# Attention half: pieces of the software-pipelined schedule moved, layer-norm work split into halves, bank assignment derived from the schedule

A Trainium2 kernel in raw Bass, reviewed for correctness before it was run.

## The reference

~~~python
import numpy as np
import jax
import jax.numpy as jnp
def _softmax(x, axis=-1):
    return jax.nn.softmax(x, axis=axis)
def _gelu(x):
    return jax.nn.gelu(x, approximate=True)
def _silu(x):
    return jax.nn.silu(x)
def _sigmoid(x):
    return jax.nn.sigmoid(x)
def _layernorm(x, axis=-1, eps=1e-05):
    m = jnp.mean(x, axis=axis, keepdims=True)
    v = jnp.var(x, axis=axis, keepdims=True)
    return (x - m) / jnp.sqrt(v + eps)
def _scatter_add(tgt, idx, src, axis=0):
    return tgt.at[idx].add(src)
def _segment_sum(src, seg, n):
    return jax.ops.segment_sum(src, seg, n)
kernel_name = 'mk_flamingo_gated_d1_seqx_r4_a04bdc'
def setup_inputs(seed: int=0):
    np.random.seed(seed)
    _w = jnp.asarray
    def _rec_inputs():
        import jax
        import jax.numpy as jnp
        _rk = jax.random.key(seed)
        x = -0.0002928 + 1 * jax.random.normal(jax.random.fold_in(_rk, 1), (16, 512, 256), jnp.float32)
        _lenS = 512 - jax.random.randint(jax.random.fold_in(_rk, 7), (16,), 0, max(1, 512 // 4) + 1, jnp.int32)
        _lenS2 = 1601 - jax.random.randint(jax.random.fold_in(_rk, 8), (16,), 0, max(1, 1601 // 4) + 1, jnp.int32)
        _ctx_1024P = jax.random.normal(jax.random.fold_in(_rk, 11), (16, 16, 256), jnp.float32)
        _ctx_1024c = jax.random.dirichlet(jax.random.fold_in(_rk, 511), 0.3 * jnp.ones((16,), jnp.float32), (16, 1601))
        _ctx_1024t = jnp.einsum('bsk,bkd->bsd', _ctx_1024c, _ctx_1024P)
        _ctx_1024t = _ctx_1024t * jax.lax.rsqrt(jnp.mean(jnp.square(_ctx_1024t)) + 1e-12) * 0.953939
        ctx_1024 = -0.000292821 + 1.00034 * (_ctx_1024t + 0.3 * jax.random.normal(jax.random.fold_in(_rk, 611), (16, 1601, 256), jnp.float32))
        _g = jax.random.normal(jax.random.fold_in(_rk, 9001), (2, 1), jnp.float32)
        _g = jnp.sign(_g) * jnp.maximum(jnp.abs(_g), 1.0) + (_g == 0) * 1.0
        g_xattn = _g[0]
        g_ffn = _g[1]
        return (x, ctx_1024, g_xattn, g_ffn)
    x, ctx_1024, g_xattn, g_ffn = _rec_inputs()
    def _L0_xattn_setup():
        import jax, jax.numpy as jnp
        import numpy as np
        HIDDEN = 256
        HEADS = 16
        HEAD_DIM = HIDDEN // HEADS
        SCALE = 1.0 / np.sqrt(HEAD_DIM).astype(np.float32)
        key = jax.random.key(seed)
        ks = jax.random.split(key, 8)
        b, t = (2, 512)
        x = jax.random.normal(ks[0], (b, t, HIDDEN), dtype=jnp.float32)
        context = x
        s = 0.02
        Wq = jax.random.normal(ks[1], (HIDDEN, HIDDEN), dtype=jnp.float32) * s
        Wk = jax.random.normal(ks[2], (HIDDEN, HIDDEN), dtype=jnp.float32) * s
        Wv = jax.random.normal(ks[3], (HIDDEN, HIDDEN), dtype=jnp.float32) * s
        Wo = jax.random.normal(ks[4], (HIDDEN, HIDDEN), dtype=jnp.float32) * s
        bo = jnp.zeros((HIDDEN,), dtype=jnp.float32)
        return {'x': x, 'context': context, 'Wq': Wq, 'Wk': Wk, 'Wv': Wv, 'Wo': Wo, 'bo': bo}
    _L0_xattn_all = _L0_xattn_setup()
    _L0_xattn_in = {k: v for k, v in _L0_xattn_all.items() if k in ('Wq', 'Wk', 'Wv', 'Wo', 'bo')}
    del _L0_xattn_all
    def _L0_ffn_setup():
        import jax, jax.numpy as jnp
        import numpy as np
        CAPACITY = 2
        B, S, D, E, I = (4, 1024, 256, 8, 1024)
        key = jax.random.key(seed)
        k0, k1, k2, k3, k4 = jax.random.split(key, 5)
        x = jax.random.normal(k0, (B, S, D), dtype=jnp.float32)
        gate_w = jax.random.normal(k1, (E, D), dtype=jnp.float32) * 0.006
        w_gate = jax.random.normal(k2, (E, I, D), dtype=jnp.float32) * (1.0 / np.sqrt(D))
        w_up = jax.random.normal(k3, (E, I, D), dtype=jnp.float32) * (1.0 / np.sqrt(D))
        w_down = jax.random.normal(k4, (E, D, I), dtype=jnp.float32) * (1.0 / np.sqrt(I))
        return {'x': x, 'gate_w': gate_w, 'w_gate': w_gate, 'w_up': w_up, 'w_down': w_down}
    _L0_ffn_all = _L0_ffn_setup()
    _L0_ffn_in = {k: v for k, v in _L0_ffn_all.items() if k in ('gate_w', 'w_gate', 'w_up', 'w_down')}
    del _L0_ffn_all
    return {'x': x, 'ctx_1024': ctx_1024, 'g_xattn': g_xattn, 'g_ffn': g_ffn, 'L0_xattn_Wq': _L0_xattn_in['Wq'], 'L0_xattn_Wk': _L0_xattn_in['Wk'], 'L0_xattn_Wv': _L0_xattn_in['Wv'], 'L0_xattn_Wo': _L0_xattn_in['Wo'], 'L0_xattn_bo': _L0_xattn_in['bo'], 'L0_ffn_gate_w': _L0_ffn_in['gate_w'], 'L0_ffn_w_gate': _L0_ffn_in['w_gate'], 'L0_ffn_w_up': _L0_ffn_in['w_up'], 'L0_ffn_w_down': _L0_ffn_in['w_down']}
def reference(x, ctx_1024, g_xattn, g_ffn, L0_xattn_Wq, L0_xattn_Wk, L0_xattn_Wv, L0_xattn_Wo, L0_xattn_bo, L0_ffn_gate_w, L0_ffn_w_gate, L0_ffn_w_up, L0_ffn_w_down):
    import jax
    import jax.numpy as jnp
    def _L0_xattn_ref(x, context, Wq, Wk, Wv, Wo, bo):
        import jax, jax.numpy as jnp
        import numpy as np
        HIDDEN = 256
        HEADS = 16
        HEAD_DIM = HIDDEN // HEADS
        SCALE = 1.0 / np.sqrt(HEAD_DIM).astype(np.float32)
        b, t, c = x.shape
        kv_t = context.shape[1]
        q = x @ Wq.T
        k = context @ Wk.T
        v = context @ Wv.T
        q = q.reshape(b, t, HEADS, HEAD_DIM).transpose(0, 2, 1, 3)
        k = k.reshape(b, kv_t, HEADS, HEAD_DIM).transpose(0, 2, 1, 3)
        v = v.reshape(b, kv_t, HEADS, HEAD_DIM).transpose(0, 2, 1, 3)
        scores = jnp.einsum('bhqd,bhkd->bhqk', q, k) * SCALE
        causal = jnp.tril(jnp.ones((t, kv_t), dtype=bool))
        scores = jnp.where(causal[None, None, :, :], scores, -jnp.inf)
        probs = jax.nn.softmax(scores, axis=-1)
        y = jnp.einsum('bhqk,bhkd->bhqd', probs, v)
        y = y.transpose(0, 2, 1, 3).reshape(b, t, c)
        return y @ Wo.T + bo
    def _L0_ffn_ref(x, gate_w, w_gate, w_up, w_down):
        import jax, jax.numpy as jnp
        import numpy as np
        CAPACITY = 2
        B, S, D = x.shape
        E = gate_w.shape[0]
        k = S // E * CAPACITY
        logits = jnp.einsum('bsd,ed->bse', x, gate_w)
        affinity = jax.nn.softmax(logits, axis=-1)
        affinity = jnp.transpose(affinity, (0, 2, 1))
        gating, idx = jax.lax.top_k(affinity, k)
        bidx = jnp.arange(B)[:, None, None]
        x_in = x[bidx, idx]
        h = jax.nn.silu(jnp.einsum('bekd,eid->beki', x_in, w_gate)) * jnp.einsum('bekd,eid->beki', x_in, w_up)
        x_e = jnp.einsum('beki,edi->bekd', h, w_down)
        out = jnp.zeros_like(x).at[bidx, idx].add(gating[..., None] * x_e)
        return out
    x = x + jnp.tanh(g_xattn[0]) * _L0_xattn_ref(_layernorm(x, axis=-1), ctx_1024, L0_xattn_Wq, L0_xattn_Wk, L0_xattn_Wv, L0_xattn_Wo, L0_xattn_bo)
    x = x + jnp.tanh(g_ffn[0]) * _L0_ffn_ref(_layernorm(x, axis=-1), L0_ffn_gate_w, L0_ffn_w_gate, L0_ffn_w_up, L0_ffn_w_down)
    return x
_drawn_inputs = setup_inputs
def setup_inputs(seed=0):
    import zlib
    import numpy as np
    out = dict(_drawn_inputs(seed))
    spreads = {'L0_xattn_bo': (0.0, 0.1)}
    factors = {'L0_xattn_Wq': 8.0, 'L0_xattn_Wk': 8.0}
    for name, (base, spread) in spreads.items():
        noise = np.random.default_rng([zlib.crc32(name.encode()), seed]).standard_normal(out[name].shape)
        drawn = base * np.exp(spread * noise) if base else spread * noise
        out[name] = jnp.asarray(drawn.astype(out[name].dtype))
    for name, factor in factors.items():
        out[name] = (out[name] * factor).astype(out[name].dtype)
    return out
~~~

## The kernel before

This version passed the check below.

Parts that the change does not touch are left out, as marked.

~~~python
from contextlib import ExitStack
import concourse.bass as bass
from concourse import mybir
ALU = mybir.AluOpType
ACT = mybir.ActivationFunctionType
AX = mybir.AxisListType
F32 = mybir.dt.float32
BF16 = mybir.dt.bfloat16
U32 = mybir.dt.uint32
P = 128
BATCH = 16
T = 512
D = 256
HEADS = 16
HD = D // HEADS
NT = T // P
NH2 = D // P
GROUPS = 4
GH = HEADS // GROUPS
EXPERTS = 8
SLOTS = T // EXPERTS * 2
INNER = 1024
EPS = 1e-5
NEG = -1e30
PRODUCTS = [(c, rw, rs) for c in range(NH2) for rw, rs in ((0, 0), (0, 1), (1, 0))]
STACK = 6 * HD
ROWS = STACK + 2
MAX_UNITS = [(0, 0, 4), (1, 0, 2), (1, 2, 2)] + [(i, h, 1) for i in (2, 3) for h in range(GH)]
NMAX = len(MAX_UNITS)
SC_UNITS = []
for _h in (0, 2):
    SC_UNITS += [(_h, 1, (0,)), (_h, 1, (1, 3)), (_h + 1, 1, (0,)), (_h + 1, 1, (1, 3)), (_h, 2, (2,))]
NSC = len(SC_UNITS)
SC_BANK = [0, 1, 2, 0, 1, 2, 0, 1, 2, 1]
SC_BEFORE = [6 - NSC, 9 - NSC, 8 - NSC, 0, 1, 2, 3, 4, 5, 7]
PWIDTH = [T - P * j for j in range(NT)]
POFF = [0, 512, 1024, 896]
PALL = sum(PWIDTH)
def steps(body, jobs_only=False):
    b = body
    order = []
    extra = {
        0: {0: [("ln1", b + 1)], 1: [("mt", b - 1, 3), ("mt+", b - 1, 3), ("yt", b - 1, 0)],
            2: [("yt+", b - 1, 0), ("yb", b - 2, 1)],
            3: [("yb+", b - 2, 1), ("ln1+", b + 1)], 4: [("mrow", b - 1, 3), ("o", b - 2, 0), ("o+", b - 2, 0)],
            5: [("o", b - 2, 1), ("o+", b - 2, 1)],
            6: [("tx", b + 1, 0), ("tx+", b + 1, 0)], 7: [("tx", b + 1, 1), ("tx+", b + 1, 1)],
            8: [("tc", b + 1, 0), ("tc+", b + 1, 0)], 9: [("tc", b + 1, 1), ("tc+", b + 1, 1)]},
        1: {0: [("stack", b, 2)], 1: [("mt", b, 0), ("mt+", b, 0), ("yt", b - 1, 1)], 2: [("yt+", b - 1, 1)],
            3: [("ln2", b - 2)], 4: [("q", b + 1, 0), ("q+", b + 1, 0)], 6: [("q", b + 1, 1), ("q+", b + 1, 1)],
            7: [("mrow", b, 0)], 8: [("ln2+", b - 2)]},
        2: {0: [("stack", b, 3), ("qstore", b + 1), ("xs", b - 2)],
            1: [("mt", b, 1), ("mt+", b, 1), ("yt", b - 1, 2)], 2: [("yt+", b - 1, 2)],
            3: [("yb", b - 1, 0), ("yb+", b - 1, 0)], 4: [("k", b + 1, 0), ("k+", b + 1, 0)],
            6: [("k", b + 1, 1), ("k+", b + 1, 1)], 7: [("mrow", b, 1)],
            8: [("xt", b - 2, 0), ("xt+", b - 2, 0), ("res", b - 1)],
            9: [("xt", b - 2, 1), ("xt+", b - 2, 1), ("vaug", b)]},
        3: {0: [("kstore", b + 1)], 1: [("mt", b, 2), ("mt+", b, 2), ("yt", b - 1, 3), ("load", b + 2)],
            2: [("yt+", b - 1, 3)], 3: [("ll", b - 2), ("ll+", b - 2)],
            4: [("v", b + 1, 0), ("v+", b + 1, 0)], 5: [("lt", b - 2), ("lt+", b - 2)],
            6: [("v", b + 1, 1), ("v+", b + 1, 1), ("stack", b + 1, 0)], 7: [("mrow", b, 2)],
            8: [("save", b - 2)], 10: [("stack", b + 1, 1)]},
    }
    for g in range(GROUPS):
        sc = (b, g - 2) if g >= 2 else (b - 1, g + 2)
        pv = (b, g - 3) if g >= 3 else (b - 1, g + 1)
        for k in range(NMAX):
            order.append(("max", b, g, k))
            if k < NSC:
                order.append(("sc", *sc, k))
            if k in (1, 3, 5, 7):
                order.append(("pv", *pv, k // 2))
            if k == 8:
                order.append(("pv+", *pv))
            order += extra[g].get(k, [])
    return [p for p in order if not isinstance(p[1], int) or 0 <= p[1] < BATCH]
JOB_ORDER = [("mt", 3), ("yt", 0), ("yb", 1), ("o", 0), ("o", 1), ("tx", 0), ("tx", 1), ("tc", 0), ("tc", 1),
             ("mt", 0), ("yt", 1), ("q", 0), ("q", 1),
             ("mt", 1), ("yt", 2), ("yb", 0), ("k", 0), ("k", 1), ("xt", 0), ("xt", 1),
             ("mt", 2), ("yt", 3), ("ll", 0), ("v", 0), ("lt", 0), ("v", 1)]
JOB_BANK = {job: i % 2 for i, job in enumerate(JOB_ORDER)}
JOBS_A_BATCH = {"yt": 4, "yb": 2, "o": 2, "tx": 2, "tc": 2, "mt": 4, "q": 2, "k": 2, "xt": 2, "ll": 1, "lt": 1, "v": 2}
def key(p):
    return (p[0], p[2] if len(p) > 2 else 0)
def count(b, per, k):
    return b * per + k
def wait(eng, s, value):
    if not isinstance(value, int) or value > 0:
        eng.wait_ge(s, value)
def wait_apart(eng, s, value, passed):
    wait(eng, s, value)
    if not isinstance(value, int):
        eng.sem_inc(passed, 1)
def flamingo(nc, x, ctx_kv, g_xattn, g_ffn, wq, wk, wv, wo, bo, gate_w, w_gate, w_up, w_down, out):
    with ExitStack() as stack:
        def sem(name):
            return stack.enter_context(nc.semaphore(name))
        def sb(ctx, name, shape, dt):
            return ctx.enter_context(nc.sbuf_tensor(name, shape, dt))
        bank = [stack.enter_context(nc.psum_tensor(f"bank{i}", [P, 512], F32)) for i in range(8)]
        max_bank, sc_bank, pv_bank, job_bank = bank[0:2], bank[2:5], bank[5], bank[6:8]
        q_dram = nc.dram_tensor("q_parts", [BATCH, GROUPS, 3, HD * GH, T], BF16, kind="Internal").ap()
        k_dram = nc.dram_tensor("k_parts", [BATCH, GROUPS, 3, HD * GH, T], BF16, kind="Internal").ap()
        m_dram = nc.dram_tensor("m_parts", [BATCH, GROUPS, 2, GH * NT, P], BF16, kind="Internal").ap()
        tok_dram = nc.dram_tensor("tokens", [BATCH * T, 2 * D], BF16, kind="Internal").ap()
        ident = sb(stack, "ident", [P, P], F32)
        identb = sb(stack, "identb", [P, P], BF16)
        aff = sb(stack, "aff", [P, NT, EXPERTS * BATCH], F32)
        tanh_g = sb(stack, "tanh_g", [P, 2], F32)
        passed = {n: sem(f"passed_{n}") for n in ("dve", "pool", "sp")}
        with ExitStack() as ctx:
            attention(nc, ctx, stack, sb, sem, locals())
        with ExitStack() as ctx:
            experts(nc, ctx, sb, sem, locals())
def attention(nc, ctx, stack, sb, sem, g):
# ... lines 116 to 125 left out
    minus_half = sb(ctx, "minus_half", [P, NT], F32)
    x_t = sb(ctx, "x_t", [P, NT, D], F32)
    ctx_t = sb(ctx, "ctx_t", [P, NT, D], F32)
    res_t = sb(ctx, "res_t", [P, NT, D], F32)
    xn = sb(ctx, "xn", [P, NT, D], F32)
    xT = sb(ctx, "xT", [P, 2, NH2, T], BF16)
    cT = sb(ctx, "cT", [P, 2, NH2, T], BF16)
# ... lines 133 to 144 left out
    ynT = sb(ctx, "ynT", [P, 2, NH2, T], BF16)
    x1 = sb(ctx, "x1", [P, NT, D], F32)
    xn2 = sb(ctx, "xn2", [P, NT, D], F32)
    tok = sb(ctx, "tok", [P, NT, 2 * D], BF16)
    xn2T = sb(ctx, "xn2T", [P, NH2, T], F32)
    stats = {n: sb(ctx, f"{n}_stats", [P, NT, 6], F32) for n in ("ln1", "ln2")}
    mean_var = {n: sb(ctx, f"{n}_mv", [P, NT, 2], F32) for n in ("ln1", "ln2")}
    var_eps = {n: sb(ctx, f"{n}_ve", [P, NT], F32) for n in ("ln1", "ln2")}
    rstd = {n: sb(ctx, f"{n}_rstd", [P, NT], F32) for n in ("ln1", "ln2")}
    lmax = sb(ctx, "lmax", [P, NT, 1], F32)
    logit = sb(ctx, "logit", [P, NT, EXPERTS], F32)
# ... lines 156 to 158 left out
    with ExitStack() as tmp:
# ... lines 160 to 163 left out
        loaded, gates_loaded, consts, cast, turned, hi_taken, evac, tanh_done, bias_done = (
            sem(n) for n in ("loaded", "gates_loaded", "consts", "cast", "turned", "hi_taken", "evac", "tanh_done", "bias_done"))
        order = [(n, o) for n in ("wq", "wk", "wv", "wo") for o in range(NH2)]
        def turned_weights(name, o, i, r, src_bank):
            dst, src = wT[name][:, r, i, o * P:(o + 1) * P], src_bank[:, i * P:(i + 1) * P]
            if name in ("wq", "wk"):
                dst = dst.rearrange("p (g d h) -> p g h d", g=2, h=GH)
                src = src.rearrange("p (g h d) -> p g h d", g=2, h=GH)
            return dst, src
        with nc.Block() as block:
            @block.sync
# ... lines 175 to 197 left out
            def _(dve):
                nc.vector.memset(ks[STACK:ROWS, :, :, :], 1.0).then_inc(cast, 1)
                dve.wait_ge(consts, 9)
                nc.vector.tensor_copy(identb[:, :], ident[:, :]).then_inc(cast, 1)
                for n, (name, o) in enumerate(order):
                    dve.wait_ge(hi_taken, n + 1)
                    for i in range(NH2):
                        dst, src = turned_weights(name, o, i, 1, job_bank[n % 2])
                        hi, _ = turned_weights(name, o, i, 0, job_bank[n % 2])
                        last = nc.vector.tensor_tensor(dst, src, hi, ALU.subtract)
                    last.then_inc(evac, 1)
                dve.wait_ge(gates_loaded, 48)
# ... lines 210 to 212 left out
            def _(pe):
                pe.wait_ge(loaded, 80)
                pe.wait_ge(consts, 9)
                for n, (name, o) in enumerate(order):
                    if n >= 2:
                        pe.wait_ge(evac, n - 1)
# ... lines 219 to 221 left out
                    last.then_inc(turned, 1)
                n = len(order)
                pe.wait_ge(evac, n - 1)
                for i in range(NH2):
# ... lines 226 to 262 left out
    lmax_done, lexp_done, lsum_done, lrec_done, aff_done = (
        sem(n) for n in ("lmax_done", "lexp_done", "lsum_done", "lrec_done", "aff_done"))
    def rounds(eng, body):
        for b in (-1, 0, 1, 2):
            for p in steps(b):
# ... lines 268 to 274 left out
    def free_bank(pe, b, p):
# ... lines 276 to 280 left out
        else:
# ... lines 282 to 284 left out
            q = q[-1]
        wait(pe, read[q[0]], count(q[1], JOBS_A_BATCH[q[0]], key(q)[1] + 1))
    with nc.Block() as block:
        @block.sync
        def _(sp):
            def hold(s, value):
                wait_apart(sp, s, value, passed["sp"])
            def load(b):
                hold(ln_done["ln1"], count(b, NT, 0))
                sp.dma_start(x_t[:, :, :], x[b].rearrange("(i p) d -> p i d", p=P)).then_inc(x_loaded, 16)
                hold(filled["tc"], count(b, NH2, 0))
                sp.dma_start(ctx_t[:, :, :], ctx_kv[b][0:T, :].rearrange("(i p) d -> p i d", p=P)).then_inc(ctx_loaded, 16)
            def piece(body, p):
                kind, b = p[0], p[1]
                if kind == "load":
# ... lines 300 to 334 left out
                elif kind == "save":
                    hold(ln_stats["ln2"], count(b, NT, NT))
                    sp.dma_start(out[b].rearrange("(i p) d -> p i d", p=P), x1[:, :, :]).then_inc(x1_stored, 16)
                    hold(tok_lo, count(b, 1, 1))
                    if isinstance(b, int):
                        dst = tok_dram[b * T:(b + 1) * T, :]
                    else:
                        dst = tok_dram[bass.ts(b, T), :]
                    sp.dma_start(dst.rearrange("(i p) d -> p i d", p=P), tok[:, :, :]).then_inc(tok_stored, 16)
            load(0)
            rounds(sp, piece)
            sp.wait_ge(x1_stored, 16 * BATCH)
            sp.wait_ge(tok_stored, 16 * BATCH)
        @block.tensor
        def _(pe):
            def piece(body, p):
                kind, b = p[0], p[1]
                if key(p) in JOB_BANK:
# ... lines 353 to 369 left out
                elif kind == "sc":
# ... lines 371 to 376 left out
                    for h in range(nh):
                        for j in tiles:
                            dst = sc_bank[SC_BANK[k]]
                            nc.tensor.matmul(dst[:, at:at + PWIDTH[j]], ks[:, gr, h0 + h, j * P:(j + 1) * P],
                                             qs[:, gr, h0 + h, j * P:T], start=True, stop=False)
                            last = nc.tensor.matmul(dst[:, at:at + P], identb[:, :], mask_kq[:, :],
                                                    start=False, stop=True)
                            at += PWIDTH[j]
                    last.then_inc(sc_filled, 1)
                elif kind == "pv":
# ... lines 387 to 396 left out
                    if j == NT - 1:
                        last.then_inc(pv_filled, 1)
                elif kind == "mt":
                    gr = p[2]
                    wait(pe, max_read, count(b, GROUPS * NMAX, (gr + 1) * NMAX))
                    nc.tensor.transpose(to[0:GH * NT, 0:P], mx[:, gr % 2, :, :].rearrange("p h i -> p (h i)"),
                                        ident[:, :]).then_inc(filled[kind], 1)
                elif kind == "yt":
                    wait(pe, pv_read, count(b, GROUPS, p[2] + 1))
                    for i in range(NT):
                        last = nc.tensor.transpose(to[:, i * P:(i + 1) * P], yT[:, i * P:(i + 1) * P], ident[:, :])
                    last.then_inc(filled[kind], 1)
                elif kind in ("yb", "tx", "tc", "xt"):
                    half = p[2]
                    src = {"yb": yq, "tx": xn, "tc": ctx_t, "xt": xn2}[kind]
                    if kind == "yb":
                        wait(pe, read["yt"], count(b, GROUPS, 2 * half + 2))
                    elif kind == "tx":
                        wait(pe, ln_done["ln1"], count(b, NT, NT))
                    elif kind == "tc":
                        wait(pe, ctx_loaded, count(b, 16, 16))
                    else:
                        wait(pe, ln_done["ln2"], count(b, NT, NT))
                    for i in range(NT):
                        last = nc.tensor.transpose(to[:, i * P:(i + 1) * P], src[:, i, half * P:(half + 1) * P],
                                                   ident[:, :])
                    last.then_inc(filled[kind], 1)
                elif kind in ("q", "k"):
                    t = p[2]
                    src, made = (xT, "tx") if kind == "q" else (cT, "tc")
                    wait(pe, read[made], count(b, 2, 2))
                    for n, (c, rw, rs) in enumerate(PRODUCTS):
                        last = nc.tensor.matmul(to[:, :], wT["w" + kind][:, rw, c, t * P:(t + 1) * P],
                                                src[:, rs, c, :], start=(n == 0), stop=(n == len(PRODUCTS) - 1))
                    last.then_inc(filled[kind], 1)
                elif kind in ("v", "o"):
                    src, made = (cT, "tc") if kind == "v" else (ynT, "yb")
                    wait(pe, read[made], count(b, 2, 2))
                    for i2 in range(2):
                        i = 2 * p[2] + i2
                        for n, (c, rw, rs) in enumerate(PRODUCTS):
                            last = nc.tensor.matmul(to[:, i2 * D:(i2 + 1) * D], src[:, rs, c, i * P:(i + 1) * P],
                                                    wT["w" + kind][:, rw, c, :], start=(n == 0),
                                                    stop=(n == len(PRODUCTS) - 1))
                    last.then_inc(filled[kind], 1)
                elif kind == "ll":
                    wait(pe, read["xt"], count(b, 2, 2))
                    for c in range(NH2):
                        for i in range(NT):
# ... lines 446 to 448 left out
                    last.then_inc(filled[kind], 1)
                elif kind == "lt":
                    wait(pe, read["ll"], count(b, 1, 1))
                    nc.tensor.transpose(to[:, 0:P], llT[:, :], ident[:, :]).then_inc(filled[kind], 1)
            rounds(pe, piece)
        @block.scalar
        def _(act):
            def piece(body, p):
                kind, b = p[0], p[1]
                job = kind[:-1] if kind.endswith("+") else None
                if job and (job, key(p)[1]) in JOB_BANK:
                    src = job_bank[JOB_BANK[(job, key(p)[1])]]
                if kind == "sc":
                    gr, k = p[2], p[3]
# ... lines 463 to 471 left out
                elif kind == "pv+":
                    n = count(b, GROUPS, p[2])
                    wait(act, pv_filled, n + 1)
                    wait(act, filled["yt"], n)
                    nc.scalar.activation(yT[:, :], pv_bank[:, :], ACT.Copy).then_inc(pv_read, 1)
                elif kind == "mt+":
                    n = count(b, GROUPS, p[2])
                    wait(act, filled["mt"], n + 1)
                    wait(act, mrow_stored, n * 16)
                    nc.scalar.activation(m_parts[:, 0, :], src[0:GH * NT, 0:P], ACT.Copy, scale=-1.0)\
                        .then_inc(hi_done["mt"], 1)
                elif kind in ("tx+", "tc+", "yb+", "xt+"):
                    half = p[2]
                    dst, user, per = {"tx": (xT, "q", 2), "tc": (cT, "v", 2), "yb": (ynT, "o", 2),
                                      "xt": (xn2T, "ll", 1)}[job]
                    wait(act, filled[job], count(b, 2, half + 1))
                    wait(act, filled[user], count(b, per, 0))
                    if job == "xt":
                        nc.scalar.activation(dst[:, half, :], src[:, :], ACT.Copy).then_inc(read[job], 1)
                    else:
                        nc.scalar.activation(dst[:, 0, half, :], src[:, :], ACT.Copy).then_inc(hi_done[job], 1)
                elif kind in ("q+", "k+"):
                    t = p[2]
                    wait(act, filled[job], count(b, 2, t + 1))
                    wait(act, stored[job], count(b, 96, 0))
                    nc.scalar.activation(parts[job][:, 0, t, :], src[:, :], ACT.Copy).then_inc(hi_done[job], 1)
                elif kind == "v+":
                    wait(act, filled["v"], count(b, 2, p[2] + 1))
                    wait(act, vaug_done, count(b, 1, 0))
                    nc.scalar.activation(v_new[:, 2 * p[2]:2 * p[2] + 2, :],
                                         src[:, :].rearrange("p (i d) -> p i d", i=2), ACT.Copy).then_inc(read["v"], 1)
                elif kind == "ll+":
                    wait(act, filled["ll"], count(b, 1, 1))
                    wait(act, filled["lt"], count(b, 1, 0))
                    nc.scalar.activation(llT[:, :], src[:, 0:P], ACT.Copy).then_inc(read["ll"], 1)
                elif kind == "lt+":
                    wait(act, read["lt"], count(b, 1, 1))
                    wait(act, aff_done, count(b, 1, 0))
                    nc.scalar.activation(lexp[:, :, :], logit[:, :, :], ACT.Exp).then_inc(lexp_done, 1)
            rounds(act, piece)
        @block.vector
        def _(dve):
            def norm_stats(n, src, b):
                for i in range(NT):
                    nc.vector.bn_stats(stats[n][:, i, :], src[:, i, :]).then_inc(ln_stats[n], 1)
                wait_apart(dve, ln_stats[n], count(b, NT, NT), passed["dve"])
                for i in range(NT):
                    nc.vector.bn_aggr(mean_var[n][:, i, :], stats[n][:, i, :]).then_inc(ln_aggr[n], 1)
                wait(dve, ln_aggr[n], count(b, NT, NT))
                wait(dve, ln_rstd[n], count(b, 1, 0))
                nc.vector.tensor_scalar_add(var_eps[n][:, :], mean_var[n][:, :, 1], EPS).then_inc(ln_var[n], 1)
            def norm_apply(n, dst, src, b):
                wait(dve, ln_rstd[n], count(b, 1, 1))
                for i in range(NT):
                    nc.vector.tensor_scalar(dst[:, i, :], src[:, i, :], mean_var[n][:, i, 0:1],
                                            rstd[n][:, i:i + 1], ALU.subtract, ALU.mult).then_inc(ln_done[n], 1)
            def piece(body, p):
                kind, b = p[0], p[1]
                job = kind[:-1] if kind.endswith("+") else None
                if job and (job, key(p)[1]) in JOB_BANK:
                    src = job_bank[JOB_BANK[(job, key(p)[1])]]
                if kind == "max":
                    gr, k = p[2], p[3]
                    i, h0, nh = MAX_UNITS[k]
                    w = P * (i + 1)
                    if k == 0:
                        wait(dve, filled["mt"], count(b, GROUPS, gr - 1))
                    wait(dve, max_filled, count(b, GROUPS * NMAX, gr * NMAX + k + 1))
                    nc.vector.tensor_reduce(mx[:, gr % 2, h0:h0 + nh, i], max_bank[(gr * NMAX + k) % 2][
                        :, 0:nh * w].rearrange("p (h w) -> p h w", h=nh), AX.X, ALU.max).then_inc(max_read, 1)
                elif kind == "mt+":
                    wait(dve, hi_done["mt"], count(b, GROUPS, p[2] + 1))
                    nc.vector.scalar_tensor_tensor(m_parts[:, 1, :], src[0:GH * NT, 0:P], -1.0, m_parts[:, 0, :],
                                                   ALU.mult, ALU.subtract).then_inc(read["mt"], 1)
                elif kind in ("tx+", "tc+", "yb+"):
                    half = p[2]
                    dst = {"tx": xT, "tc": cT, "yb": ynT}[job]
                    wait(dve, hi_done[job], count(b, 2, half + 1))
                    nc.vector.tensor_tensor(dst[:, 1, half, :], src[:, :], dst[:, 0, half, :], ALU.subtract)\
                        .then_inc(read[job], 1)
                elif kind in ("q+", "k+"):
                    t = p[2]
                    n = count(b, 4, t + (2 if job == "k" else 0))
                    wait(dve, hi_done[job], count(b, 2, t + 1))
                    wait(dve, rest_split, n - 1)
                    nc.vector.tensor_tensor(rest[:, t, :], src[:, :], parts[job][:, 0, t, :], ALU.subtract)\
                        .then_inc(read[job], 1)
                elif kind == "yt+":
                    gr = p[2]
                    n = count(b, GROUPS, gr + 1)
                    wait(dve, filled["yt"], n)
                    view = src[:, :].rearrange("p (i h c) -> p i h c", i=NT, h=GH)
                    nc.vector.reciprocal(rden[:, :, :, :], view[:, :, :, HD:HD + 1]).then_inc(rden_done, 1)
                    wait(dve, rden_done, n)
                    wait(dve, filled["yb"], count(b, 2, gr // 2 - 1))
                    nc.vector.tensor_tensor(
                        yq[:, :, gr * GH * HD:(gr + 1) * GH * HD].rearrange("p i (h d) -> p i h d", h=GH),
                        view[:, :, :, 0:HD], rden[:, :, :, :].broadcast_to([P, NT, GH, HD]), ALU.mult)\
                        .then_inc(read["yt"], 1)
                elif kind == "o+":
                    t = p[2]
                    wait(dve, filled["o"], count(b, 2, t + 1))
                    wait(dve, res_done, count(b, 1, 1))
                    if t == 0:
                        wait(dve, x1_stored, count(b, 16, 0))
                        wait(dve, ln_done["ln2"], count(b, NT, 0))
                    nc.vector.scalar_tensor_tensor(
                        x1[:, 2 * t:2 * t + 2, :], src[:, :].rearrange("p (i d) -> p i d", i=2), tanh_g[:, 0:1],
                        res_t[:, 2 * t:2 * t + 2, :], ALU.mult, ALU.add).then_inc(read["o"], 1)
                elif kind == "ln1":
                    wait(dve, x_loaded, count(b, 16, 16))
                    norm_stats("ln1", x_t, b)
                elif kind == "ln1+":
                    wait(dve, filled["tx"], count(b, 2, 0))
                    norm_apply("ln1", xn, x_t, b)
                elif kind == "ln2":
                    wait(dve, read["o"], count(b, 2, 2))
                    norm_stats("ln2", x1, b)
                elif kind == "ln2+":
                    wait(dve, filled["xt"], count(b, 2, 0))
                    wait(dve, tok_lo, count(b, 1, 0))
                    norm_apply("ln2", xn2, x1, b)
                elif kind == "vaug":
                    wait(dve, pv_filled, count(b, GROUPS, 0))
                    wait(dve, read["v"], count(b, 2, 2))
                    nc.vector.tensor_copy(v_aug[:, :, :, 0:HD],
                                          v_new[:, :, :].rearrange("p i (h d) -> p i h d", h=HEADS))\
                        .then_inc(vaug_done, 1)
                elif kind == "lt+":
                    wait(dve, filled["lt"], count(b, 1, 1))
                    view = src[:, 0:P].rearrange("p (i e) -> p i e", i=NT)[:, :, 0:EXPERTS]
                    nc.vector.tensor_reduce(lmax[:, :, 0], view, AX.X, ALU.max).then_inc(lmax_done, 1)
                    wait(dve, lmax_done, count(b, 1, 1))
                    wait(dve, lexp_done, count(b, 1, 0))
                    nc.vector.tensor_tensor(logit[:, :, :], view, lmax[:, :, :].broadcast_to([P, NT, EXPERTS]),
                                            ALU.subtract).then_inc(read["lt"], 1)
                    wait(dve, lexp_done, count(b, 1, 1))
                    nc.vector.tensor_reduce(lsum[:, :, 0], lexp[:, :, :], AX.X, ALU.add).then_inc(lsum_done, 1)
                    wait(dve, lsum_done, count(b, 1, 1))
                    nc.vector.reciprocal(lrec[:, :, :], lsum[:, :, :]).then_inc(lrec_done, 1)
                    wait(dve, lrec_done, count(b, 1, 1))
                    dst = aff[:, :, :].rearrange("p i (e b) -> p i e b", b=BATCH)
                    dst = dst[:, :, :, b:b + 1] if isinstance(b, int) else dst[:, :, :, bass.ds(b, 1)]
                    nc.vector.tensor_tensor(dst.rearrange("p i e o -> p i (e o)"), lexp[:, :, :],
                                            lrec[:, :, :].broadcast_to([P, NT, EXPERTS]),
                                            ALU.mult).then_inc(aff_done, 1)
            rounds(dve, piece)
        @block.gpsimd
        def _(pool):
            def piece(body, p):
                kind, b = p[0], p[1]
                if kind in ("ln1", "ln2"):
                    wait(pool, ln_var[kind], count(b, 1, 1))
                    wait(pool, ln_done[kind], count(b, NT, 0))
                    nc.gpsimd.tensor_tensor(out=rstd[kind][:, :], in0=var_eps[kind][:, :], in1=minus_half[:, :],
                                            op=ALU.pow).then_inc(ln_rstd[kind], 1)
                elif kind in ("q+", "k+"):
                    job, t = kind[0], p[2]
                    wait_apart(pool, read[job], count(b, 2, t + 1), passed["pool"])
                    nc.gpsimd.tensor_copy(parts[job][:, 1, t, :], rest[:, t, :]).then_inc(part_mid, 1)
                    wait(pool, part_mid, count(b, 4, t + (2 if job == "k" else 0) + 1))
                    nc.gpsimd.tensor_tensor(out=parts[job][:, 2, t, :], in0=rest[:, t, :],
                                            in1=parts[job][:, 1, t, :], op=ALU.subtract).then_inc(rest_split, 1)
                elif kind == "res":
                    wait(pool, res_loaded, count(b, 16, 16))
                    nc.gpsimd.tensor_tensor(out=res_t[:, :, :], in0=res_t[:, :, :],
                                            in1=bias[:, :].unsqueeze(1).broadcast_to([P, NT, D]),
                                            op=ALU.add).then_inc(res_done, 1)
                elif kind == "xs":
                    wait(pool, ln_done["ln2"], count(b, NT, NT))
                    wait_apart(pool, tok_stored, count(b, 16, 0), passed["pool"])
                    nc.gpsimd.tensor_copy(tok[:, :, 0:D], xn2[:, :, :]).then_inc(tok_hi, 1)
                    wait(pool, tok_hi, count(b, 1, 1))
                    nc.gpsimd.tensor_tensor(out=tok[:, :, D:2 * D], in0=xn2[:, :, :], in1=tok[:, :, 0:D],
                                            op=ALU.subtract).then_inc(tok_lo, 1)
            part_mid = sem("part_mid")
            rounds(pool, piece)
def experts(nc, ctx, sb, sem, g):
    ident, identb, aff, tanh_g, passed = g["ident"], g["identb"], g["aff"], g["tanh_g"], g["passed"]
# ... lines 651 to 653 left out
    CHUNK = BATCH // 4
    CHUNKS = BATCH // CHUNK
    IT = INNER // P
    WJOBS = 12
    ROUNDS = SLOTS // 8
# ... lines 659 to 661 left out
    top_atf = sb(ctx, "top_atf", [P, SLOTS], F32)
    batch_base = sb(ctx, "batch_base", [P, EXPERTS * BATCH], F32)
    row_of = sb(ctx, "row_of", [P, EXPERTS * BATCH], U32)
    gating = sb(ctx, "gating", [P, EXPERTS * BATCH], F32)
    row_now = sb(ctx, "row_now", [P, 2, BATCH], U32)
    gate_now = sb(ctx, "gate_now", [P, 2, BATCH], F32)
    w_raw = {"gate": sb(ctx, "gate_raw", [P, IT, D], F32), "up": sb(ctx, "up_raw", [P, IT, D], F32),
             "down": sb(ctx, "down_raw", [P, NH2, INNER], F32)}
# ... lines 670 to 681 left out
    S = {n: sem(n) for n in names}
# ... lines 683 to 685 left out
    PARTS = ("gate", "up", "down")
    def schedule(pair):
        order = []
        for par in range(2):
            e = pair * 2 + par
            for c in range(CHUNKS):
                nxt = (e, par, c + 1) if c + 1 < CHUNKS else (e + 1, 1 - par, 0)
                aft = (e, par, c + 2) if c + 2 < CHUNKS else (e + 1, 1 - par, c + 2 - CHUNKS)
                last = (e, par, c - 1) if c else (e - 1, 1 - par, CHUNKS - 1)
                if c == 1:
                    order.append(("columns", e + 1, 1 - par, 0))
                order += [("gather", *aft, s) for s in range(CHUNK)]
                for it in range(IT):
                    order.append(("up", e, par, c, it))
                    if it in (0, 2, 4, 6):
                        order.append(("tok", *nxt, it // 2))
                    if it in (1, 3, 5):
                        order.append(("weights", e + 1, 1 - par, 0, 3 * c + it // 2))
                    if it == 7 and c in (1, 2, 3):
                        order.append(("load", e + 2, par, 0, PARTS[c - 1]))
                order += [("down", *last, s) for s in range(CHUNK)]
        return [p for p in order if not isinstance(p[1], int) or 0 <= p[1] < EXPERTS]
    def run(eng, piece, first, final):
        for p in first:
# ... lines 710 to 719 left out
    BEFORE = ([("load", 0, 0, 0, n) for n in PARTS] + [("weights", 0, 0, 0, k) for k in range(WJOBS)]
              + [("load", 1, 1, 0, n) for n in PARTS] + [("columns", 0, 0, 0)]
              + [("gather", 0, 0, c, s) for c in range(2) for s in range(CHUNK)]
              + [("tok", 0, 0, 0, s) for s in range(CHUNK)])
    AFTER = [("down", EXPERTS - 1, 1, CHUNKS - 1, s) for s in range(CHUNK)]
    def is_first(e):
        return isinstance(e, int) and e == 0
    def weights_bank(e, k):
        return tok_bank if is_first(e) and k % 2 else w_bank
    def weights_dst(par, r, k):
        part, q = PARTS[k // 4], k % 4
        if part == "down":
            return w_out[:, par, r, 2 * q:2 * q + 2, :].rearrange("p i d -> p (i d)")
        return w_in[part][:, par, r, q // 2, (q % 2) * 512:(q % 2 + 1) * 512]
    with nc.Block() as block:
        @block.sync
        def _(sp):
            src = {"gate": g["w_gate"], "up": g["w_up"], "down": g["w_down"]}
            def piece(p):
                if p[0] == "load":
                    _, e, _, _, n = p
                    wait(sp, S["w_turned"], (e - 1) * WJOBS + 4 * (PARTS.index(n) + 1))
# ... lines 742 to 745 left out
        def _(pool):
            nc.gpsimd.iota(batch_base[:, :], pattern=[[0, EXPERTS], [T, BATCH]], base=0, channel_multiplier=0,
                           allow_small_or_imprecise_dtypes=True).then_inc(S["base_made"], 1)
            def piece(p):
                kind, e, par, c = p[:4]
                n = e * CHUNKS + c
                if kind == "weights" and is_first(e):
                    k = p[4]
                    wait(pool, S["w_copied"], k + 1)
# ... lines 755 to 943 left out
INPUTS = ["x", "ctx_1024", "g_xattn", "g_ffn", "L0_xattn_Wq", "L0_xattn_Wk", "L0_xattn_Wv", "L0_xattn_Wo",
          "L0_xattn_bo", "L0_ffn_gate_w", "L0_ffn_w_gate", "L0_ffn_w_up", "L0_ffn_w_down"]
def kernel(**inputs):
# ... lines 947 to 951 left out
    for name in INPUTS:
        a = np.ascontiguousarray(inputs[name])
        arrays[f"in_{name}"] = a
        args.append(nc.dram_tensor(f"in_{name}", a.shape, mybir.dt.from_np(a.dtype), kind="ExternalInput").ap())
    args.append(nc.dram_tensor("out_0", (BATCH, T, D), F32, kind="ExternalOutput").ap())
# ... lines 957 to 960 left out
~~~

## The change

The change spreads the layer-norm work more evenly over a body: `ln1`, `ln1+`, `ln2` and `ln2+` each become two pieces of two row tiles, and the `ln1` statistics move one body earlier, with a prologue for batch 0. To feed them, the load of batch `b + 2` moves to the first group, the context transposes move to groups 1 and 2, and the stores of the maxima go out sooner after they are made. The PSUM job banks are now computed from `steps` itself, so the table cannot drift from the order. The arithmetic is meant to stay the same.

~~~diff
--- before.py
+++ after.py
@@ -35,32 +35,33 @@
 SC_BEFORE = [6 - NSC, 9 - NSC, 8 - NSC, 0, 1, 2, 3, 4, 5, 7]
 PWIDTH = [T - P * j for j in range(NT)]
 POFF = [0, 512, 1024, 896]
 PALL = sum(PWIDTH)
-def steps(body, jobs_only=False):
+def steps(body):
     b = body
-    order = []
+    order = [("ln1", 0, 0), ("ln1", 0, 1)] if isinstance(b, int) and b == -1 else []
     extra = {
-        0: {0: [("ln1", b + 1)], 1: [("mt", b - 1, 3), ("mt+", b - 1, 3), ("yt", b - 1, 0)],
-            2: [("yt+", b - 1, 0), ("yb", b - 2, 1)],
-            3: [("yb+", b - 2, 1), ("ln1+", b + 1)], 4: [("mrow", b - 1, 3), ("o", b - 2, 0), ("o+", b - 2, 0)],
-            5: [("o", b - 2, 1), ("o+", b - 2, 1)],
-            6: [("tx", b + 1, 0), ("tx+", b + 1, 0)], 7: [("tx", b + 1, 1), ("tx+", b + 1, 1)],
-            8: [("tc", b + 1, 0), ("tc+", b + 1, 0)], 9: [("tc", b + 1, 1), ("tc+", b + 1, 1)]},
-        1: {0: [("stack", b, 2)], 1: [("mt", b, 0), ("mt+", b, 0), ("yt", b - 1, 1)], 2: [("yt+", b - 1, 1)],
-            3: [("ln2", b - 2)], 4: [("q", b + 1, 0), ("q+", b + 1, 0)], 6: [("q", b + 1, 1), ("q+", b + 1, 1)],
-            7: [("mrow", b, 0)], 8: [("ln2+", b - 2)]},
-        2: {0: [("stack", b, 3), ("qstore", b + 1), ("xs", b - 2)],
-            1: [("mt", b, 1), ("mt+", b, 1), ("yt", b - 1, 2)], 2: [("yt+", b - 1, 2)],
+        0: {0: [("ln1+", b + 1, 0)], 1: [("mt", b - 1, 3), ("mt+", b - 1, 3), ("yt", b - 1, 0)],
+            2: [("mrow", b - 1, 3), ("yt+", b - 1, 0), ("yb", b - 2, 1)], 3: [("yb+", b - 2, 1)],
+            4: [("o", b - 2, 0), ("o+", b - 2, 0), ("ln1+", b + 1, 1)],
+            5: [("o", b - 2, 1), ("o+", b - 2, 1), ("load", b + 2)],
+            7: [("tx", b + 1, 0), ("tx+", b + 1, 0)], 9: [("tx", b + 1, 1), ("tx+", b + 1, 1)]},
+        1: {0: [("stack", b, 2)], 1: [("mt", b, 0), ("mt+", b, 0), ("yt", b - 1, 1)],
+            2: [("mrow", b, 0), ("yt+", b - 1, 1)],
+            3: [("ln2", b - 2, 0)], 4: [("q", b + 1, 0), ("q+", b + 1, 0)], 5: [("ln2", b - 2, 1)],
+            6: [("q", b + 1, 1), ("q+", b + 1, 1)], 7: [("tc", b + 1, 0), ("tc+", b + 1, 0)],
+            8: [("ln2+", b - 2, 0)], 9: [("ln2+", b - 2, 1)]},
+        2: {0: [("stack", b, 3), ("qstore", b + 1), ("xs", b - 2), ("tc", b + 1, 1), ("tc+", b + 1, 1)],
+            1: [("mt", b, 1), ("mt+", b, 1), ("yt", b - 1, 2)], 2: [("mrow", b, 1), ("yt+", b - 1, 2)],
             3: [("yb", b - 1, 0), ("yb+", b - 1, 0)], 4: [("k", b + 1, 0), ("k+", b + 1, 0)],
-            6: [("k", b + 1, 1), ("k+", b + 1, 1)], 7: [("mrow", b, 1)],
+            6: [("k", b + 1, 1), ("k+", b + 1, 1)],
             8: [("xt", b - 2, 0), ("xt+", b - 2, 0), ("res", b - 1)],
             9: [("xt", b - 2, 1), ("xt+", b - 2, 1), ("vaug", b)]},
-        3: {0: [("kstore", b + 1)], 1: [("mt", b, 2), ("mt+", b, 2), ("yt", b - 1, 3), ("load", b + 2)],
-            2: [("yt+", b - 1, 3)], 3: [("ll", b - 2), ("ll+", b - 2)],
+        3: {0: [("kstore", b + 1)], 1: [("mt", b, 2), ("mt+", b, 2), ("yt", b - 1, 3)],
+            2: [("mrow", b, 2), ("yt+", b - 1, 3)], 3: [("ll", b - 2), ("ll+", b - 2)],
             4: [("v", b + 1, 0), ("v+", b + 1, 0)], 5: [("lt", b - 2), ("lt+", b - 2)],
-            6: [("v", b + 1, 1), ("v+", b + 1, 1), ("stack", b + 1, 0)], 7: [("mrow", b, 2)],
-            8: [("save", b - 2)], 10: [("stack", b + 1, 1)]},
+            6: [("v", b + 1, 1), ("v+", b + 1, 1), ("stack", b + 1, 0)], 7: [("ln1", b + 2, 0)],
+            8: [("save", b - 2)], 9: [("ln1", b + 2, 1)], 10: [("stack", b + 1, 1)]},
     }
     for g in range(GROUPS):
         sc = (b, g - 2) if g >= 2 else (b - 1, g + 2)
         pv = (b, g - 3) if g >= 3 else (b - 1, g + 1)
@@ -73,16 +74,12 @@
             if k == 8:
                 order.append(("pv+", *pv))
             order += extra[g].get(k, [])
     return [p for p in order if not isinstance(p[1], int) or 0 <= p[1] < BATCH]
-JOB_ORDER = [("mt", 3), ("yt", 0), ("yb", 1), ("o", 0), ("o", 1), ("tx", 0), ("tx", 1), ("tc", 0), ("tc", 1),
-             ("mt", 0), ("yt", 1), ("q", 0), ("q", 1),
-             ("mt", 1), ("yt", 2), ("yb", 0), ("k", 0), ("k", 1), ("xt", 0), ("xt", 1),
-             ("mt", 2), ("yt", 3), ("ll", 0), ("v", 0), ("lt", 0), ("v", 1)]
-JOB_BANK = {job: i % 2 for i, job in enumerate(JOB_ORDER)}
-JOBS_A_BATCH = {"yt": 4, "yb": 2, "o": 2, "tx": 2, "tc": 2, "mt": 4, "q": 2, "k": 2, "xt": 2, "ll": 1, "lt": 1, "v": 2}
 def key(p):
     return (p[0], p[2] if len(p) > 2 else 0)
+JOBS_A_BATCH = {"yt": 4, "yb": 2, "o": 2, "tx": 2, "tc": 2, "mt": 4, "q": 2, "k": 2, "xt": 2, "ll": 1, "lt": 1, "v": 2}
+JOB_BANK = {job: i % 2 for i, job in enumerate(key(p) for p in steps(BATCH // 2) if p[0] in JOBS_A_BATCH)}
 def count(b, per, k):
     return b * per + k
 def wait(eng, s, value):
     if not isinstance(value, int) or value > 0:
@@ -510,20 +507,22 @@
                     nc.scalar.activation(lexp[:, :, :], logit[:, :, :], ACT.Exp).then_inc(lexp_done, 1)
             rounds(act, piece)
         @block.vector
         def _(dve):
-            def norm_stats(n, src, b):
-                for i in range(NT):
+            def norm_stats(n, src, b, half):
+                for i in (2 * half, 2 * half + 1):
                     nc.vector.bn_stats(stats[n][:, i, :], src[:, i, :]).then_inc(ln_stats[n], 1)
+                if half == 0:
+                    return
                 wait_apart(dve, ln_stats[n], count(b, NT, NT), passed["dve"])
                 for i in range(NT):
                     nc.vector.bn_aggr(mean_var[n][:, i, :], stats[n][:, i, :]).then_inc(ln_aggr[n], 1)
                 wait(dve, ln_aggr[n], count(b, NT, NT))
                 wait(dve, ln_rstd[n], count(b, 1, 0))
                 nc.vector.tensor_scalar_add(var_eps[n][:, :], mean_var[n][:, :, 1], EPS).then_inc(ln_var[n], 1)
-            def norm_apply(n, dst, src, b):
+            def norm_apply(n, dst, src, b, half):
                 wait(dve, ln_rstd[n], count(b, 1, 1))
-                for i in range(NT):
+                for i in (2 * half, 2 * half + 1):
                     nc.vector.tensor_scalar(dst[:, i, :], src[:, i, :], mean_var[n][:, i, 0:1],
                                             rstd[n][:, i:i + 1], ALU.subtract, ALU.mult).then_inc(ln_done[n], 1)
             def piece(body, p):
                 kind, b = p[0], p[1]
@@ -579,19 +578,19 @@
                         x1[:, 2 * t:2 * t + 2, :], src[:, :].rearrange("p (i d) -> p i d", i=2), tanh_g[:, 0:1],
                         res_t[:, 2 * t:2 * t + 2, :], ALU.mult, ALU.add).then_inc(read["o"], 1)
                 elif kind == "ln1":
                     wait(dve, x_loaded, count(b, 16, 16))
-                    norm_stats("ln1", x_t, b)
+                    norm_stats("ln1", x_t, b, p[2])
                 elif kind == "ln1+":
                     wait(dve, filled["tx"], count(b, 2, 0))
-                    norm_apply("ln1", xn, x_t, b)
+                    norm_apply("ln1", xn, x_t, b, p[2])
                 elif kind == "ln2":
                     wait(dve, read["o"], count(b, 2, 2))
-                    norm_stats("ln2", x1, b)
+                    norm_stats("ln2", x1, b, p[2])
                 elif kind == "ln2+":
                     wait(dve, filled["xt"], count(b, 2, 0))
                     wait(dve, tok_lo, count(b, 1, 0))
-                    norm_apply("ln2", xn2, x1, b)
+                    norm_apply("ln2", xn2, x1, b, p[2])
                 elif kind == "vaug":
                     wait(dve, pv_filled, count(b, GROUPS, 0))
                     wait(dve, read["v"], count(b, 2, 2))
                     nc.vector.tensor_copy(v_aug[:, :, :, 0:HD],
@@ -619,9 +618,9 @@
         @block.gpsimd
         def _(pool):
             def piece(body, p):
                 kind, b = p[0], p[1]
-                if kind in ("ln1", "ln2"):
+                if kind in ("ln1", "ln2") and p[2] == 1:
                     wait(pool, ln_var[kind], count(b, 1, 1))
                     wait(pool, ln_done[kind], count(b, NT, 0))
                     nc.gpsimd.tensor_tensor(out=rstd[kind][:, :], in0=var_eps[kind][:, :], in1=minus_half[:, :],
                                             op=ALU.pow).then_inc(ln_rstd[kind], 1)
~~~

## The check

The check is the build for the chip, then a run in the instruction-level simulator with its race detector on. The run must end, and the outputs must be finite and agree with the reference within bounds. The ways it can end:

A. it passes
B. a data race: two accesses to the same memory (SBUF, PSUM or DRAM) that nothing orders, a PSUM bank conflict among them
C. a semaphore race: a wait that different increments can meet, or an increment or clear that is not ordered with a wait and can change what the wait sees
D. deadlock or hang: instructions wait on each other for ever, whether the build finds the cycle, the simulator stops, or the run times out
E. NaN or inf turns up in an output or on the way
F. wrong values: finite, but they differ from the reference by more than the check allows
G. a read of memory that was never written or still holds another tile's data, or an access out of bounds
H. the build refuses the kernel: no space, an operand or instruction that the hardware rules do not allow, or a check of the builder such as low-precision accumulation
I. the chip stops the program with an error

## The review, before the run

Every engine walks the same list from `steps`, keeping its own pieces. A moved piece is therefore safe only if no wait points forward past an engine that must itself advance first.

**Layer-norm halves.** `norm_stats` returns after half 0. Half 1 waits for `count(b, NT, NT)`, which is all four `bn_stats`, then aggregates. Each `norm_apply` half adds 2 to `ln_done`, so a batch still gives 4. The pool acts only for `p[2] == 1`, so `ln_rstd` gets one increment per batch. Safe.

**`x_t`.** `load(b + 2)` holds for `ln_done["ln1"] >= 4(b + 2)`. This is met by `("ln1+", b + 1, 1)` at group 0, k = 4, just before the load at k = 5. The stats for `b + 2` come at group 3 and wait on `x_loaded`. Safe.

**`mean_var`, `rstd`.** The stats for `b + 2` follow both applies of `b + 1` on DVE, and its wait for all four `bn_stats` before the `bn_aggr` covers those applies too. The pool's `pow` waits for `ln_done` of the earlier batches. Safe.

**`xT`, `cT`.** `tx+` waits for `filled["q"]` and `tc+` for `filled["v"]` of the batch before. `k` and `v` wait for both `read["tc"]`. Safe.

**Job banks.** `steps(8)` gives 26 jobs, an even number, so the banks alternate across the body boundary. `tc` 0 gets bank 1 and `tc` 1 bank 0. `JOB_ORDER` and `jobs_only` are gone, and only a hidden use in `free_bank` could break the build.

**Loop range.** The furthest lookahead is still `b + 2`, so `ln1` adds no index beyond the one `load` already had.

**`ctx_t` and the SP queue.** This deserves the least trust. `load` is unchanged. After the `x_t` DMA it executes `hold(filled["tc"], count(b, NH2, 0))` before the `ctx_t` DMA. For batch `b + 2` that is `filled["tc"] >= 2(b + 2)`, so both context transposes of batch `b + 1` must be finished. Before the change they stood at group 0, k = 8 and 9, and the load at group 3, k = 1. Now the load is at group 0, k = 5, while `("tc", b + 1, 0)` is at group 1, k = 7 and `("tc", b + 1, 1)` at group 2, k = 0.

SP is one in-order stream. While it holds there it cannot issue what follows: `("stack", b, 2)` at group 1, k = 0 and `("mrow", b, 0)` at group 1, k = 2. In `steps`, `max` and `sc` are appended ahead of `extra[g]`, so before `("tc", b + 1, 1)` PE must run `("max", b, 2, 0)` and `("sc", b, 0, 0)`. The first needs the group-2 stack of q and k parts. The second needs the stored maxima of group 0.

Working it through:
- Body -1: `load(1)` needs `filled["tc"] >= 2`. There is no `max` or `sc`, because batch -1 is filtered out. PE runs `tx`, `q` and `tc` of batch 0 without SP, so the count reaches 2. SP goes on to `stack(0, 0)` and `stack(0, 1)`.
- Body 0: `load(2)` needs `ln_done >= 8`, which DVE reaches, and then `filled["tc"] >= 4`.
- PE completes `max` for groups 0 and 1 and `tc(1, 0)`, so the count is 3.
- PE then stops at `max(0, 2, 0)`, waiting for `stack(0, 2)`.
- SP stops at 3 < 4 and never issues `stack(0, 2)`.

The cycle is SP `load(2)` → PE `tc(1, 1)` → PE `max(0, 2, 0)` → SP `stack(0, 2)`. A second one runs through `sc(0, 0, 0)` and `mrow(0, 0)`. No other engine issues the stack: the pool's pieces are shown in full, and the visible ACT pieces contain none. The left-out SP and PE lines could hide a different dependency, but `max` must read the group's q and k parts from somewhere, and the ring has no spare copy.

**Numerics.** Operands and rounding are unchanged. No race appears before the stop.

Chances: A 4%, B 1%, C 1%, D 90%, E 0%, F 1%, G 1%, H 2%, I 0%.

Forecast: D

## The result

The version deadlocked.

~~~text
DeadlockException: Deadlock detected!
simulate(): machine quiescent with 17 timeline(s) still parked — deadlock:
  core 0 I-1086: parked on SemWait { wait: SyncWait { sync_type: semaphore, id: 117, ant_name: Some("stack_loaded2"), wait_mode: sem_ge_imm, wait_value: Some(96), wait_reg: None }, receive_overhead_ns: 12 }
  core 0 I-228: parked on SemWait { wait: SyncWait { sync_type: semaphore, id: 132, ant_name: Some("tc_filled"), wait_mode: sem_ge_imm, wait_value: Some(4), wait_reg: None }, receive_overhead_ns: 0 }
  core 0 I-4823: parked on SemWait { wait: SyncWait { sync_type: semaphore, id: 161, ant_name: Some("sc_filled"), wait_mode: sem_ge_imm, wait_value: Some(1), wait_reg: None }, receive_overhead_ns: 8 }
  core 0 I-4825: parked on DeviceAcquire { device: Engine { engine: Activation, component: WAIT_STAGE }, role: OTHER, parts: DeviceParts { mask: 65535, mode: 0 } }
  core 0 I-5969: parked on SemWait { wait: SyncWait { sync_type: semaphore, id: 159, ant_name: Some("max_filled"), wait_mode: sem_ge_imm, wait_value: Some(23), wait_reg: None }, receive_overhead_ns: 7 }
  core 0 I-5971: parked on DeviceAcquire { device: Engine { engine: DVE, component: WAIT_STAGE }, role: OTHER, parts: DeviceParts { mask: 65535, mode: 0 } }
  core 0 I-5973: parked on DeviceAcquire { device: Engine { engine: DVE, component: WAIT_STAGE }, role: OTHER, parts: DeviceParts { mask: 65535, mode: 0 } }
  core 0 I-5975: parked on DeviceAcquire { device: Engine { engine: DVE, component: WAIT_STAGE }, role: OTHER, parts: DeviceParts { mask: 65535, mode: 0 } }
  core 0 I-5977: parked on DeviceAcquire { device: Engine { engine: DVE, component: WAIT_STAGE }, role: OTHER, parts: DeviceParts { mask: 65535, mode: 0 } }
  core 0 I-5979: parked on DeviceAcquire { device: Engine { engine: DVE, component: WAIT_STAGE }, role: OTHER, parts: DeviceParts { mask: 65535, mode: 0 } }
  core 0 I-5981: parked on DeviceAcquire { device: Engine { engine: DVE, component: WAIT_STAGE }, role: OTHER, parts: DeviceParts { mask: 65535, mode: 0 } }
  core 0 I-5983: parked on DeviceAcquire { device: Engine { engine: DVE, component: WAIT_STAGE }, role: OTHER, parts: DeviceParts { mask: 65535, mode: 0 } }
  core 0 I-7307: parked on SemWait { wait: SyncWait { sync_type: semaphore, id: 147, ant_name: Some("k_read"), wait_mode: sem_ge_imm, wait_value: Some(3), wait_reg: None }, receive_overhead_ns: 35 }
  core 0 I-7309: parked on DeviceAcquire { device: Engine { engine: Pool, component: WAIT_STAGE }, role: OTHER, parts: DeviceParts { mask: 65535, mode: 0 } }
[cut]
~~~

## The repair

A later version passed the same check. Against the failing version:

~~~diff
--- before.py
+++ after.py
@@ -37,29 +37,29 @@
 POFF = [0, 512, 1024, 896]
 PALL = sum(PWIDTH)
 def steps(body):
     b = body
     order = [("ln1", 0, 0), ("ln1", 0, 1)] if isinstance(b, int) and b == -1 else []
     extra = {
         0: {0: [("ln1+", b + 1, 0)], 1: [("mt", b - 1, 3), ("mt+", b - 1, 3), ("yt", b - 1, 0)],
             2: [("mrow", b - 1, 3), ("yt+", b - 1, 0), ("yb", b - 2, 1)], 3: [("yb+", b - 2, 1)],
             4: [("o", b - 2, 0), ("o+", b - 2, 0), ("ln1+", b + 1, 1)],
-            5: [("o", b - 2, 1), ("o+", b - 2, 1), ("load", b + 2)],
+            5: [("o", b - 2, 1), ("o+", b - 2, 1)],
             7: [("tx", b + 1, 0), ("tx+", b + 1, 0)], 9: [("tx", b + 1, 1), ("tx+", b + 1, 1)]},
         1: {0: [("stack", b, 2)], 1: [("mt", b, 0), ("mt+", b, 0), ("yt", b - 1, 1)],
             2: [("mrow", b, 0), ("yt+", b - 1, 1)],
             3: [("ln2", b - 2, 0)], 4: [("q", b + 1, 0), ("q+", b + 1, 0)], 5: [("ln2", b - 2, 1)],
             6: [("q", b + 1, 1), ("q+", b + 1, 1)], 7: [("tc", b + 1, 0), ("tc+", b + 1, 0)],
             8: [("ln2+", b - 2, 0)], 9: [("ln2+", b - 2, 1)]},
         2: {0: [("stack", b, 3), ("qstore", b + 1), ("xs", b - 2), ("tc", b + 1, 1), ("tc+", b + 1, 1)],
             1: [("mt", b, 1), ("mt+", b, 1), ("yt", b - 1, 2)], 2: [("mrow", b, 1), ("yt+", b - 1, 2)],
             3: [("yb", b - 1, 0), ("yb+", b - 1, 0)], 4: [("k", b + 1, 0), ("k+", b + 1, 0)],
-            6: [("k", b + 1, 1), ("k+", b + 1, 1)],
+            5: [("load", b + 2)], 6: [("k", b + 1, 1), ("k+", b + 1, 1)],
             8: [("xt", b - 2, 0), ("xt+", b - 2, 0), ("res", b - 1)],
             9: [("xt", b - 2, 1), ("xt+", b - 2, 1), ("vaug", b)]},
         3: {0: [("kstore", b + 1)], 1: [("mt", b, 2), ("mt+", b, 2), ("yt", b - 1, 3)],
             2: [("mrow", b, 2), ("yt+", b - 1, 3)], 3: [("ll", b - 2), ("ll+", b - 2)],
             4: [("v", b + 1, 0), ("v+", b + 1, 0)], 5: [("lt", b - 2), ("lt+", b - 2)],
             6: [("v", b + 1, 1), ("v+", b + 1, 1), ("stack", b + 1, 0)], 7: [("ln1", b + 2, 0)],
             8: [("save", b - 2)], 9: [("ln1", b + 2, 1)], 10: [("stack", b + 1, 1)]},
     }
     for g in range(GROUPS):
~~~

## Which parts matter

Each of these was run through the same check:

- only the part of the repair at lines 46 to 46 (from `5: [("o", b - 2, 1), ("o+", b - 2, 1), ("load", b + 2)],`) of the failing version: deadlocked, as before
- only the part of the repair at lines 56 to 56 (from `6: [("k", b + 1, 1), ("k+", b + 1, 1)],`) of the failing version: failed with a data race ("RaceCondition: Single-core race (core 0) / WRITE(x_t) without proper synchronization with prior op WRITE(x_t) that updates x_loaded to 32, but this WRITE only waited on x_loaded >= 16. Both are SDMA packets (numbered per (queue, engine) ring, over the whole run, in the order their producers registered them): prior is packets on HWDGE queue of SP (qSPDynamicHW) engines 0,1,2,3,4,5,6,7,8,9,10,11,12,13,14,15 (#10 on engine 0); current is packets on HWDGE queue of SP (qSPDynamicHW) engines 0,1,2,3,4,5,6,7,8,9,10,11,12,13,14,15 (#18 on engine 0): same ring (e")

## Why

**The lines.** `load` holds twice on the SP stream. Before the `ctx_t` DMA it executes `hold(filled["tc"], count(b, NH2, 0))`, unchanged by the edit. For `("load", b + 2)` this asks for 2(b + 2) context transposes, all of them up to batch `b + 1`.

Before the edit, `("tc", b + 1, 0)` and `("tc", b + 1, 1)` stood at group 0, k = 8 and 9, and the load at group 3, k = 1. The edit put the load at group 0, k = 5. It put the two transposes at group 1, k = 7 and at group 2, k = 0. The hold now points forward in the list.

**Code order in body 0.**
1. Group 0, k = 5: `("load", 2)` on SP.
2. Group 1, k = 0: `("stack", 0, 2)` on SP.
3. Group 1, k = 7: `("tc", 1, 0)` on PE.
4. Group 2, k = 0: `("max", 0, 2, 0)` on PE, appended before the extras of that k.
5. Group 2, k = 0, among the extras: `("tc", 1, 1)` on PE.

SP waits at 1 for `filled["tc"] >= 4`. The fourth increment comes from 5. PE cannot reach 5, because at 4 it waits for the data that SP would issue at 2. SP is in order and stands at 1, so neither moves.

**The tool's numbers.**
- `tc_filled`, value 4, is `count(2, 2, 0)`. ACT's `tc+` for batch 1, half 1 also asks for 4, but in ACT's order it lies behind the `sc` piece where ACT is parked. This waiter is therefore SP. By the order above the semaphore stands at 3.
- `max_filled`, value 23, is 0 · 44 + 2 · 11 + 0 + 1, with `NMAX` = 11. DVE is at `("max", 0, 2, 0)` and groups 0 and 1 are complete.
- `stack_loaded2`, value 96, is by its name the wait for the group-2 stack, which fits PE at 4.
- `sc_filled`, value 1, is ACT waiting for the first score unit, behind 4 on PE.
- `k_read`, value 3, is the pool at `("k+", 1, 0)`, since `count(1, 2, 1)` = 3.

The last three waiters, those on `max_filled`, `sc_filled` and `k_read`, are downstream of the cycle.

**The repair.** It moves `("load", b + 2)` to group 2, k = 5. On SP, `("stack", b, 2)`, `("mrow", b, 0)` and `("stack", b, 3)` now precede the load. On PE both transposes precede it too. The hold keeps its value and points backward, so this is a cure. The load still precedes `("ln1", b + 2, 0)` at group 3, k = 7.

**The parts.** The repair is one move, and both ends are needed.
- Line 46 alone removes every load but `load(0)`. By the code, DVE would then wait for `x_loaded >= 32` at `("ln1", 1, 0)`, a different stop. The run reports a deadlock, but its parked waits are not printed.
- Line 56 alone leaves two loads of each batch after batch 0. In body -1 both copies of `load(1)` meet the same holds, with no read of `x_t` between them. The second write is unordered against the first, which raises `x_loaded` to 32, as the race message says. That run does not test the deadlock.

The halved layer norms, the pool's `p[2] == 1`, the computed `JOB_BANK` and the earlier `mrow` stay in the passing version and are not at fault.

**Not settled.** The SP lines that issue `stack` and the PE lines that wait for it are left out. That SP issues it follows from the parked waits and from the repair, which moves only an SP piece. A second cycle through `sc` and `mrow` is not shown. Keeping the early load and moving both `tc` pieces back ahead of it is not run.

## On a chip

Yes: the cycle lies in the order of the instruction streams and does not depend on timing, so a chip would hang too. The Trainium skill's page "Debugging Trainium Hangs" names an unsatisfiable set of semaphore waits as a cause of kernel hangs, ending in an execution timeout. No chip run is shown.

## The review in hindsight

The review was right, in both the letter and the cycle. The deciding step was to put numbers on an unchanged line: "For batch `b + 2` that is `filled["tc"] >= 2(b + 2)`, so both context transposes of batch `b + 1` must be finished." It then compared the new list positions of `load` and `tc`, and noticed that `max` and `sc` are appended ahead of `extra[g]`. Its "SP stops at 3 < 4" agrees with the parked wait for 4 on `tc_filled`, and its stop at `max(0, 2, 0)` agrees with the wait for 23 on `max_filled`.

One statement went further than the evidence: "A second one runs through `sc(0, 0, 0)` and `mrow(0, 0)`." The PE lines that begin the `sc` piece are left out, and PE stops one piece earlier. The parked `sc_filled` wait shows only that no score unit had been made. The forecast did not rest on it.

## What to carry to other kernels

When pieces move in a list that several in-order engines share, recompute every wait inside the moved pieces and every wait that a moved piece satisfies, including waits on lines the diff does not touch. For each one, find the list position of the increment that satisfies it. If it stands later, ask what the waiting engine still has to issue before the other engine can get there. A load that refills two buffers has two release points, and here moving it early enough for one put it ahead of the release of the other.
